# A change to a kernel

A Trainium2 kernel in raw Bass. Each change is traced through the code before it is run; then its result is given, and at the end why.

## The inputs

From the reference program:

~~~python
kernel_name = 'mk_decoder_preln_d1_seqx_r4_3ad1a2'
~~~

The reference program's inputs, by name, type and shape:

~~~text
x: float32 [4, 1024, 256]
ctx_1024: float32 [4, 77, 256]
mask_BxSxS2_ik1: int32 [4, 1024, 77]
L0_attn_Wq: float32 [256, 256]
L0_attn_bq: float32 [256]
L0_attn_Wk: float32 [256, 64]
L0_attn_bk: float32 [64]
L0_attn_Wv: float32 [256, 64]
L0_attn_bv: float32 [64]
L0_attn_Wo: float32 [256, 256]
L0_attn_bo: float32 [256]
L0_xattn_Wq: float32 [16, 256, 64]
L0_xattn_Wk: float32 [16, 256, 64]
L0_xattn_Wv: float32 [16, 256, 64]
L0_xattn_Wo: float32 [1024, 256]
L0_ffn_ln_scale: float32 [256]
L0_ffn_ln_bias: float32 [256]
L0_ffn_gate_w: float32 [8, 256]
L0_ffn_Wg: float32 [8, 256, 512]
L0_ffn_Wu: float32 [8, 256, 512]
L0_ffn_Wd: float32 [8, 512, 256]
L0_ffn_sWg: float32 [256, 512]
L0_ffn_sWu: float32 [256, 512]
L0_ffn_sWd: float32 [512, 256]
~~~

## The kernel

This version passes the check below. Parts that the changes do not touch are left out, as marked.

~~~python
import math
import concourse.bass as bass
from concourse import mybir
from contextlib import ExitStack
F32 = mybir.dt.float32
F32R = mybir.dt.float32r
BF16 = mybir.dt.bfloat16
I32 = mybir.dt.int32
U32 = mybir.dt.uint32
ALU = mybir.AluOpType
ACT = mybir.ActivationFunctionType
AX = mybir.AxisListType
P = 128
D = 256
KD = D // P
B = 4
S = 1024
TB = S // P
NT = B * TB
PRODUCTS = [(0, 0), (0, 1), (1, 0)]
LN_EPS = 1e-5
QUAD = 4
# ... lines 23 to 28 left out
NE = 8
TOP = 2
NTM = TOP * B * S // P + NE - 1
# ... lines 32 to 36 left out
HALF = 512
# ... lines 38 to 44 left out
def at(i, per, plus):
    return i * per + plus
def peeled(i, below):
    return isinstance(i, int) and i < below
def staggered(eng, n, lags, step):
    depth = max(lags) + 1
    low = depth + 1 + (depth + 1) % 2
    for s in range(low):
        step(lambda lag, s=s: (s - lag, (s - lag) % 2) if 0 <= s - lag < n else None)
# ... lines 54 to 58 left out
        step(lambda lag, s=s: (s - lag, (s - lag) % 2) if 0 <= s - lag < n else None)
# ... lines 60 to 67 left out
        for part, at_row in ((0, 0), (1, HD), (0, 2 * HD)):
# ... lines 69 to 75 left out
    X, ident, VA, q_parts, k_parts = T["X"], T["ident"], T["VA"], T["q_parts"], T["k_parts"]
# ... lines 77 to 79 left out
        def sem(name):
            return ctx.enter_context(nc.semaphore(name))
# ... lines 82 to 93 left out
        part = sb("part", [P, 2, 2, 3, HALF], F32R)
        psT = ctx.enter_context(nc.psum_tensor("psT", [P, 2, HALF], F32))
# ... lines 96 to 114 left out
        stored = T["q_stored"]
# ... lines 116 to 153 left out
            def step(quad):
                if t := quad(0):
                    i, e = t
                    pool.wait_ge(veps_done, at(i, 1, 1))
                    pool.tensor_tensor(rstd[:, e, :], var_eps[:, e, :], neg_half[:, :], ALU.pow).then_inc(rstd_done, 1)
                    pool.wait_ge(rstd_done, at(i, 1, 1))
# ... lines 160 to 251 left out
                def turn(q):
                    if t := quad(1):
                        i, e = t
                        pe.wait_ge(xn_done, at(i, QUAD, q + 1))
                        if not peeled(i, 1) or q >= 2:
                            pe.wait_ge(xnT_done, at(i, QUAD, q - 1))
                        for k in range(KD):
                            tr = pe.transpose(psT[:, q % 2, k * P:(k + 1) * P], xn[:, e, q, k * P:(k + 1) * P], ident[:, :])
                        tr.then_inc(tr_done, 1)
# ... lines 261 to 299 left out
        def sem(name):
            return ctx.enter_context(nc.semaphore(name))
# ... lines 302 to 332 left out
        def bank_of(slot, m):
            return (slot * 2 * NU + m) % RING
# ... lines 335 to 341 left out
            def load(i, slot):
                if not (isinstance(i, int) and i < SLOTS):
                    sp.wait_ge(pv_done, count(i, NC, -NC * (SLOTS - 1)))
                load_group(sp, T, i, slot)
            def rows(i, slot, half):
                sp.wait_ge(mt_done, 2 * i + half + 1)
                sp.dma_start(m_parts[i, half, :].rearrange("(u k n) -> k u n", k=4, n=32), max_parts_t[:, :]).then_inc(m_stored, 16)
                sp.wait_ge(m_stored, 16 * (2 * i + half + 1))
                for r in range(2):
                    sp.dma_start(QS.bitcast(F32)[r * ROWS + KQ:r * ROWS + KM, slot, :, half * HALF:(half + 1) * HALF],
                                 m_parts[i, half, :].rearrange("(j a r n) -> r j a n", j=2, r=2, n=HALF)[r]).then_inc(rows_set[half], 16)
# ... lines 353 to 500 left out
EARLY_TILES = 24
# ... lines 502 to 513 left out
    offset = T["place"]["QS"] + 4608
    for name, shape in (("wo_sb", [P, KD, D]), ("bo_sb", [P, D]), ("OT", [P, 2, NKV, P])):
        T[name] = nc.alloc_sbuf_tensor_at(name, shape, F32, offset=offset)
# ... lines 517 to 525 left out
def phase_self_out(nc, T):
    X, ident = T["X"], T["ident"]
    with ExitStack() as ctx:
        def sb(name, shape, dt=F32):
            return ctx.enter_context(nc.sbuf_tensor(name, shape, dt))
        def sem(name):
            return ctx.enter_context(nc.semaphore(name))
# ... lines 533 to 538 left out
        psR = ctx.enter_context(nc.psum_tensor("psR", [P, 2, HALF], F32))
        psU = ctx.enter_context(nc.psum_tensor("psU", [P, 2, HALF], F32))
        psY = ctx.enter_context(nc.psum_tensor("psY", [P, 2, HALF], F32))
# ... lines 542 to 547 left out
        y_done = sem("so_y_done")
# ... lines 549 to 552 left out
            def load(i, e):
                sp.wait_ge(rows_done, at(i, 1, -1))
                load_rows(sp, T, i, e)
# ... lines 556 to 569 left out
            def step(tile):
                if t := tile(2):
                    i, e = t
                    pe.wait_ge(turned_in, at(i, 1, 1))
                    if not peeled(i, 2):
                        pe.wait_ge(x_added, at(i, 1, -1))
                    for k in range(KD):
                        mm = pe.matmul(psY[:, e, 0:D], ONT[:, e, k, :], wo[:, k, :], start=(k == 0), stop=(k == KD - 1))
                    mm.then_inc(y_done, 1)
                if t := tile(1):
                    i, e = t
                    pe.wait_ge(norm_done, at(i, 1, 1))
                    if not peeled(i, 2):
                        pe.wait_ge(turned_in, at(i, 1, -1))
                    for k in range(KD):
                        mm = pe.transpose(psU[:, e, k * P:(k + 1) * P], ON[:, e, k * P:(k + 1) * P], ident[:, :])
                    mm.then_inc(turned, 1)
                if t := tile(0):
                    i, e = t
                    pe.wait_ge(sums_in[e], at(i - e, 8, 16))
                    if not peeled(i, 2):
                        pe.wait_ge(norm_done, at(i, 1, -1))
                    for g in range(NKV):
                        mm = pe.transpose(psR[:, e, g * P:(g + 1) * P], OT[:, e, g, :], ident[:, :])
                    mm.then_inc(rows_done, 1)
# ... lines 595 to 597 left out
            def step(tile):
                if t := tile(0):
                    i, e = t
                    rows = psR[:, e, :].rearrange("p (h r) -> p h r", r=VW)
                    dve.wait_ge(rows_done, at(i, 1, 1))
                    if not peeled(i, 2):
                        dve.wait_ge(norm_done, at(i, 1, -1))
                        dve.wait_ge(turned, at(i, 1, -1))
                    dve.reciprocal(recip[:, e, :], rows[:, :, HD]).then_inc(recip_done, 1)
                    dve.wait_ge(recip_done, at(i, 1, 1))
                    dve.tensor_tensor(ON[:, e, :].rearrange("p (h d) -> p h d", d=HD), rows[:, :, 0:HD],
                                      recip[:, e, :].rearrange("p (h a) -> p h a", a=1).to_broadcast([P, NH, HD]),
                                      ALU.mult).then_inc(norm_done, 1)
                if t := tile(2):
                    i, e = t
                    dve.wait_ge(y_done, at(i, 1, 1))
                    dve.wait_ge(bias_added, at(i, 1, 1))
                    dve.tensor_tensor(X[:, i, :], psY[:, e, 0:D], X[:, i, :], ALU.add).then_inc(x_added, 1)
# ... lines 616 to 618 left out
            def copy(i, e):
                act.wait_ge(turned, at(i, 1, 1))
                if not peeled(i, 2):
                    act.wait_ge(y_done, at(i, 1, -1))
                act.activation(ONT[:, e, :, :], psU[:, e, 0:D].rearrange("p (k n) -> p k n", k=KD), ACT.Copy).then_inc(turned_in, 1)
# ... lines 624 to 630 left out
    offset = T["context_from"] = (nc.sbuf_usable_end - sum(4 * math.prod(shape[1:]) for shape in sizes.values())) // 32 * 32
    T["cx_products"] = nc.alloc_sbuf_tensor_at("cx_products", [P, B, KD, NPK * P], F32, offset=offset)
    for name, shape in sizes.items():
        T[name] = nc.alloc_sbuf_tensor_at(name, shape, F32, offset=offset)
# ... lines 635 to 643 left out
        part = (n - 1) % KD
        rows = T[w].rearrange("(k p) n -> p k n", p=P)
        size = rows.shape[1] // KD
        eng.dma_start(T[name][:, part * size:(part + 1) * size, :], rows[:, part * size:(part + 1) * size, :]).then_inc(T["cx_in"], 16)
def phase_context(nc, T):
    ident, VO, mx_kept, mx_in = T["ident"], T["VO"], T["mx_kept"], T["mx_in"]
    KX, cx, cxT, wk, wq, wv, wo, VX, VT = (T[f"cx_{n}"] for n in ("keys", "rows", "turned", "wk", "wq", "wv", "wo", "values", "products"))
    with ExitStack() as ctx:
        def sem(name):
            return ctx.enter_context(nc.semaphore(name))
# ... lines 654 to 687 left out
        def _(pe):
# ... lines 689 to 692 left out
            def by_heads(u, w, x, done):
                r, k = divmod(u % UNITS, KD)
                for h in range(2):
                    rows = slice(h * XD, (h + 1) * XD)
# ... lines 697 to 748 left out
        def _(dve):
            def low(u):
                r, k = divmod(u, KD)
                dve.wait_ge(high_in, u + 1)
                dve.tensor_tensor(pair_columns(MA[:, :, 1, k, :], r), pair_banks(u), pair_columns(MA[:, :, 0, k, :], r),
                                  ALU.subtract).then_inc(low_in, 1)
# ... lines 755 to 764 left out
            for n in range(1, BACK, 2):
                dve.wait_ge(r_done, n + 1)
                to, source = back(n)
                dve.tensor_copy(to, source).then_inc(r_in[1], 1)
        @block.scalar
        def _(act):
# ... lines 771 to 784 left out
            for n in range(0, BACK, 2):
                act.wait_ge(r_done, n + 1)
                to, source = back(n)
                act.activation(to, source, ACT.Copy).then_inc(r_in[0], 1)
def phase_cross(nc, T):
    X, XF, LG, ident, MX, VO = T["X"], T["XF"], T["LG"], T["ident"], T["MX"], T["VO"]
    mx_kept, mx_in = T["mx_kept"], T["mx_in"]
    with ExitStack() as ctx:
        def sb(name, shape, dt=F32):
            return ctx.enter_context(nc.sbuf_tensor(name, shape, dt))
        def sem(name):
            return ctx.enter_context(nc.semaphore(name))
# ... lines 797 to 822 left out
        psY = ctx.enter_context(nc.psum_tensor("psYx", [P, 1, HALF], F32))
# ... lines 824 to 853 left out
        y_done, y_in = sem("x_y_done"), sem("x_y_in")
# ... lines 855 to 860 left out
        def _(sp):
# ... lines 862 to 866 left out
            def load(i):
                if i >= 2:
                    sp.wait_ge(s_in, 3 * (i - 2) + 3)
                sp.dma_start(mask[:, i % 2, :], mk[i, :, :]).then_inc(mask_in[i % 2], 16)
# ... lines 871 to 891 left out
        def _(pool):
# ... lines 893 to 896 left out
            def step(tile):
# ... lines 898 to 909 left out
                if (t := tile(L_E)) and isinstance(t[0], int) and t[0] < len(T["shared_split"]):
                    n = t[0]
                    high, low = T["shared_split"][n]
# ... lines 913 to 923 left out
        def _(pe):
            def step(tile):
                def scores(banks):
                    if t := tile(L_S):
# ... lines 928 to 930 left out
                        for n in banks:
                            first, heads = SBANKS[n]
# ... lines 933 to 994 left out
        def _(dve):
# ... lines 996 to 1011 left out
            def add_eps(n, t):
                i, e = t
                _, _, source, source_done, out, done = norm(n, e)
                dve.wait_ge(source_done, at(i, 1, 1))
                dve.tensor_scalar(out, source[:, 1:2], LN_EPS, None, ALU.add).then_inc(done, 1)
            def step(tile):
# ... lines 1018 to 1100 left out
        def _(act):
            def step(tile):
# ... lines 1103 to 1144 left out
FI = 512
KF = FI // P
TOPK_EPS = 1e-5
EARLY_TILES = 24
LATE = NT - EARLY_TILES
END = EARLY_TILES + NTM
NALL = END + LATE
COPIES = 6
COUNT_AT = 3
HOT_AT = 7
HOT = 4
NHOT = NT // HOT
COLS = HOT * TOP
SPLIT_FROM = HOT_AT + NHOT + 1
PIECES = [1, 1, 2, 1, 2, 2, 2, 1]
def shared_places(nc, T):
    offset = (nc.sbuf_usable_end - 24 * 1024) // 32 * 32
    T["shared_from"] = offset
    T["shared_split"], T["shared_raw"] = [], []
    for name, shape in (("swg", [P, KD, FI]), ("swu", [P, KD, FI]), ("swd", [P, KF, D])):
        size = 4 * shape[1] * shape[2]
        high = nc.alloc_sbuf_tensor_at(f"{name}_high", shape, F32R, offset=offset)
        low = nc.alloc_sbuf_tensor_at(f"{name}_low", shape, F32R, offset=offset + size)
# ... lines 1168 to 1170 left out
def expert_places(nc, T):
    T["split"] = []
    for weight, tokens in (("WG", "X"), ("WU", "XF")):
        high, low = (nc.alloc_sbuf_tensor_at(f"m_{place}_split", [P, NE, KD, FI], F32R, offset=T["place"][place])
                     for place in (tokens, weight))
        T["split"].append((T[weight], high, low))
def phase_ffn(nc, T):
    ident, LG, WD, tile_expert, slots, tokens = (T[k] for k in ("ident", "LG", "WD", "tile_expert", "slots", "tokens"))
    xf_rows, acc = T["xf_rows"], T["acc"]
    out = T["out"].rearrange("b s d -> (b s) d")
    first = EARLY_TILES * P
    SPLIT, SHARED = T["split"], T["shared_split"]
    swd_kept_rows = T["swd_kept"]
    with ExitStack() as ctx:
        def sb(name, shape, dt=F32):
            return ctx.enter_context(nc.sbuf_tensor(name, shape, dt))
        def sem(name):
            return ctx.enter_context(nc.semaphore(name))
        def psum(name, banks):
            return ctx.enter_context(nc.psum_tensor(name, [P, banks, HALF], F32))
        place = [T["place"]["WD"]]
        def table(name, shape, dt=F32):
            t = nc.alloc_sbuf_tensor_at(name, shape, dt, offset=place[0])
            place[0] += -(-4 * math.prod(shape[1:]) // 32) * 32
# ... lines 1195 to 1200 stand in the diff
        assert nc.sbuf_base <= T["shared_from"]
        psG, psU, psT, psH, psY = psum("m_psG", 2), psum("m_psU", 2), psum("m_psT", 1), psum("m_psH", 1), psum("m_psY", 2)
        A3 = [P, NT, NE]
        top = table("r_top", [P, NT])
        ex = table("r_ex", A3)
# ... lines 1206 to 1214 left out
        before = table("r_before", [P, P])
        ones = table("r_ones", [P, P])
        sums = table("r_sums", [P, 2, NT, NE])
        counts = table("r_counts", [P, NE])
        counts_i = table("r_counts_i", [P, NE], I32)
# ... lines 1220 to 1225 stand in the diff
        slot_i = table("r_slot_i", [P, NT, TOP], I32)
        weight = table("r_weight", [P, NT, TOP])
        token = table("r_token", [P, NT, TOP])
        tile_no = table("r_tile_no", [P, NTM])
        row_no = table("r_row_no", [P, P])
        pad_row = table("r_pad_row", [P, 1])
        pad = table("r_pad", [P, NTM])
# ... lines 1233 to 1242 stand in the diff
        ht_done, ht_high, ht_in = sem("m_ht_done"), sem("m_ht_high"), sem("m_ht_in")
        y_done, y_in = sem("m_y_done"), sem("m_y_in")
        added = sem("m_added")
        acc_in = [sem("m_acc_even"), sem("m_acc_odd")]
        stored = [sem("m_stored_even"), sem("m_stored_odd")]
        copied = sem("m_copied")
# ... lines 1249 to 1258 left out
        w_in, wd_in = sem("m_w_in"), sem("m_wd_in")
        w_high, w_low = sem("m_w_high"), sem("m_w_low")
        wd_high, wd_low = sem("m_wd_high"), sem("m_wd_low")
        swd_kept, swd_in = sem("m_swd_kept"), sem("m_swd_in")
        NCONST = 7
        block = ctx.enter_context(nc.Block())
        def shared(i):
            return isinstance(i, int) and (i < EARLY_TILES or i >= END)
        def number(i):
            return i if i < EARLY_TILES else i - NTM
        def of_slots(i):
# ... lines 1270 to 1284 stand in the diff
            return ap[:, :].rearrange("p (a n) -> p a n", a=1).to_broadcast([P, COLS, n])
        @block.sync
        def _(sp):
# ... lines 1288 to 1345 stand in the diff
        @block.gpsimd
        def _(pool):
            pool.memset(ones[:, :], 1.0).then_inc(const, 1)
            pool.wait_ge(const, 1)
            pool.affine_select(out=before[:, :], in_=ones[:, :], compare_op=ALU.is_gt, fill=0.0,
# ... lines 1351 to 1362 left out
            def gather(i):
                pool.wait_ge(t_done, i - 1)
                pool.indirect_dma_start(out=xt[:, i % 2, :], out_offset=None, in_=xf_rows,
                                        in_offset=bass.IndirectOffsetOnAxis(ap=tokens[:, of_slots(i):of_slots(i) + 1], axis=0)).then_inc(gathered[i % 2], 16)
            def add(i):
                pool.wait_ge(y_in, i + 1)
                if of_slots(i):
                    pool.wait_ge(added, 16 * of_slots(i))
                pool.indirect_dma_start(out=acc, out_offset=bass.IndirectOffsetOnAxis(ap=tokens[:, of_slots(i):of_slots(i) + 1], axis=0),
                                        in_=yt[:, i % 2, :], in_offset=None, compute_op=ALU.add).then_inc(added, 16)
            for q in range(NHOT):
                e = q % 2
                pool.wait_ge(hot_done, 2 * q + 2)
                pool.tensor_tensor(hot_tile[:, e, :, 1, :], hot_tile[:, e, :, 0, :], columns(weight, q, NTM), ALU.mult).then_inc(tile_hot, 1)
                pool.wait_ge(tile_hot, 2 * q + 1)
                pool.tensor_tensor(hot_tile[:, e, :, 0, :], hot_tile[:, e, :, 0, :], columns(token, q, NTM), ALU.mult).then_inc(tile_hot, 1)
            pool.wait_ge(slots_done, 5)
            gather(EARLY_TILES)
            for i in range(EARLY_TILES, END + 2):
                if i + 1 < END:
                    gather(i + 1)
                if i == EARLY_TILES + 2:
                    for e in range(2):
                        pool.wait_ge(stored[e], 16 * (EARLY_TILES // 2))
                if i >= EARLY_TILES + 2:
                    add(i - 2)
            pool.wait_ge(added, 16 * NTM)
        @block.tensor
# ... lines 1391 to 1445 stand in the diff
                    for k in range(KF):
                        for a, b in PRODUCTS:
                            mm = pe.matmul(psY[:, e_bank, 0:D], HL[a][:, e, k, :], SHARED[2][b][:, k, :],
                                           start=(k == 0 and (a, b) == PRODUCTS[0]), stop=(k == KF - 1 and (a, b) == PRODUCTS[-1]))
                    mm.then_inc(y_done, 1)
            def beside(s):
                if s == COUNT_AT:
                    pe.wait_ge(const, 2)
                    pe.wait_ge(chosen_done, 1)
                    flat = both[:, :, :].rearrange("p t e -> p (t e)")
                    pe.matmul(ps[:, 0, :, :].rearrange("p t e -> p (t e)"), before[:, :], flat, start=True, stop=True)
                    pe.matmul(ps[:, 1, :, :].rearrange("p t e -> p (t e)"), ones[:, :], flat, start=True, stop=True).then_inc(counted, 1)
                q = s - HOT_AT - 1
                if 0 <= q < NHOT:
                    pe.wait_ge(hot_done, 2 * q + 2)
                    pe.wait_ge(tile_hot, 2 * q + 2)
                    for c in range(COLS):
# ... lines 1463 to 1469 stand in the diff
                return ap.rearrange("p (t a) -> p t a", a=1).to_broadcast(A3)
            def over_t(ap):
                return ap.rearrange("p (a e) -> p a e", a=1).to_broadcast(A3)
            def route():
                n = [0]
# ... lines 1475 to 1480 left out
                dve.tensor_tensor(ex[:, :, :], LG[:, :, :], over_e(top[:, :]), ALU.subtract).then_inc(max_off, 1)
# ... lines 1482 to 1495 left out
                dve.tensor_tensor(both[:, :, :], chosen[:, 0, :, :], chosen[:, 1, :, :], ALU.add).then_inc(chosen_done, 1)
# ... lines 1497 to 1536 left out
                dve.scalar_tensor_tensor(slot_row[:, :, :], slot_tile[:, :, :], -float(P), slot_of[:, :, :], ALU.mult, ALU.add).then_inc(slots_done, 1)
# ... lines 1538 to 1541 left out
                dve.tensor_copy(tile_expert[:, :], expert[:, :]).then_inc(slots_done, 1)
            def one_hot(q):
# ... lines 1544 to 1548 left out
                dve.tensor_tensor(hot_tile[:, q % 2, :, 0, :], numbers(tile_no, NTM), columns(slot_tile, q, NTM), ALU.is_equal).then_inc(hot_done, 1)
            def slots_learn():
                dve.wait_ge(inverted, NHOT)
                dve.tensor_scalar(pad[:, :], inverse[:, 0:NTM], 0.0, pad_row[:, 0:1], ALU.is_equal, ALU.mult).then_inc(slots_done, 1)
                dve.tensor_copy(slots[:, :], inverse[:, NTM:2 * NTM]).then_inc(slots_done, 1)
                dve.wait_ge(slots_done, 4)
# ... lines 1555 to 1585 stand in the diff
                            dve.wait_ge(added, at(i, 16, -16 * (EARLY_TILES + 1)))
                        dve.tensor_scalar(yt[:, e, :], psY[:, e, 0:D], slots[:, bass.ds(of_slots(i), 1)], None, ALU.mult).then_inc(y_in, 1)
                    if has_parts(i):
# ... lines 1589 to 1594 stand in the diff
                    next(chain, None)
                if 0 <= s - HOT_AT < NHOT:
                    one_hot(s - HOT_AT)
                if s == SPLIT_FROM:
# ... lines 1599 to 1629 stand in the diff
                        act.wait_ge(slots_done, 5)
                        act.wait_ge(wd_in, 16 * NE)
                        act.wait_ge(swd_kept, 32)
                    x = act.value_load(tile_expert[0:1, bass.ds(of_slots(i) + 1, 1)], min_val=0, max_val=NE - 1)
                    act.wait_ge(y_done, at(i, 1, 1))
                    act.activation(SHARED[2][0][:, :, :], WD[:, x, :, :], ACT.Copy).then_inc(wd_high, 1)
            def beside(s):
                if s == 0:
                    act.wait_ge(max_off, 1)
                    act.activation(ex[:, :, :], ex[:, :, :], ACT.Exp).then_inc(exp_done, 1)
                x = s - SPLIT_FROM
# ... lines 1641 to 1649 stand in the diff
            return nc.dram_tensor(name, shape, dt, kind="Internal").ap()
        T["place"] = {}
        def sb(stack, name, shape, dt=F32):
            T["place"][name] = -(-nc.sbuf_base // 32) * 32
            T[name] = stack.enter_context(nc.sbuf_tensor(name, shape, dt))
        T["q_parts"] = dram("q_parts", [B, 2, NKV, GH, HD, S], F32)
# ... lines 1656 to 1661 left out
        T["mx_in"] = ctx.enter_context(nc.semaphore("mx_in"))
# ... lines 1663 to 1665 left out
        sb(ctx, "ident", [P, P])
        with ExitStack() as attention:
# ... lines 1668 to 1671 left out
            with ExitStack() as stacks:
                sb(stacks, "QS", [P, SLOTS, GH // 2, S], F32R)
                sb(stacks, "KS", [P, SLOTS, S], F32R)
                T["q_stored"] = [stacks.enter_context(nc.semaphore(f"q_stored_{e}")) for e in ("even", "odd")]
# ... lines 1676 to 1696 left out
            sb(experts, "WD", [P, NE, KF, D])
            expert_places(nc, T)
            phase_ffn(nc, T)
def kernel(**inputs):
# ... lines 1701 to 1703 left out
    def rows(name):
        return np.ascontiguousarray(inputs[name])
# ... lines 1706 to 1728 left out
    T = {name: nc.dram_tensor(f"in_{name}", a.shape, mybir.dt.from_np(a.dtype), kind="ExternalInput").ap()
         for name, a in arrays.items()}
# ... lines 1731 to 1734 left out
~~~

## The check

Each version is built for the chip and then run in the instruction-level simulator with its race detector on. The run must end, and the outputs must be finite and agree with the reference within bounds. A version can fail by a data race, a semaphore race, a deadlock, NaN or inf, wrong values, a read of memory that it has not written, or a refusal by the build. The simulator fills memory that was never written with NaN and refuses most reads of bytes that still belong to an earlier tile.

## Change 1, to the kernel above

~~~diff
--- before.py
+++ after.py
@@ -1195,6 +1195,7 @@
             return t
         xt = sb("m_x", [P, 2, D])
         xT = [sb(f"m_xT{part}", [P, 2, KD, P], F32R) for part in range(2)]
+        turned_at = nc.sbuf_base - 4 * 2 * 2 * KD * P
         SG = sb("m_silu", [P, 2, FI])
         HL = [sb(f"m_hT{part}", [P, 2, KF, P], F32R) for part in range(2)]
         yt = sb("m_y", [P, 3, D])
@@ -1220,6 +1221,7 @@
         tiles = table("r_tiles", [P, NE])
         ends = table("r_ends", [P, 2, NE])
         slot = table("r_slot", A3)
+        routed = place[0]
         slot_of = table("r_slot_of", [P, NT, TOP])
         slot_tile = table("r_slot_tile", [P, NT, TOP])
         slot_row = table("r_slot_row", [P, NT, TOP])
@@ -1233,10 +1235,15 @@
         token_f = table("r_token_f", [P, NTM])
         expert = table("r_expert", [P, NTM])
         hot_row = table("r_hot_row", [P, 2, COLS, P])
-        hot_tile = table("r_hot_tile", [P, 2, COLS, 2, NTM])
-        assert place[0] <= T["place"]["WD"] + 4 * NE * KF * D
+        hot_tile = nc.alloc_sbuf_tensor_at("r_hot_tile", [P, 2, COLS, 2, NTM], F32, offset=T["place"]["WD"])
+        assert T["place"]["WD"] + 4 * 2 * COLS * 2 * NTM <= routed
+        last_wd = T["place"]["WD"] + 4 * (NE - 1) * KF * D
+        assert place[0] <= last_wd
+        xq = [nc.alloc_sbuf_tensor_at(f"m_xq{part}", [P, KD, HALF], F32R, offset=offset) for part, offset in enumerate((turned_at, last_wd))]
+        late_sum = nc.alloc_sbuf_tensor_at("m_late", [P, LATE, D], F32, offset=T["place"]["WD"])
         ps = psY[:, 1, :].rearrange("p (k t e) -> p k t e", k=2, e=NE)
         inverse = psY[:, 1, 0:2 * NTM]
+        first_in = sem("m_first_in")
         x_in, gathered = [sem("m_x_even"), sem("m_x_odd")], [sem("m_gathered_even"), sem("m_gathered_odd")]
         t_done, t_high, t_in = sem("m_t_done"), sem("m_t_high"), sem("m_t_in")
         g_done, u_done, silu_done, h_done = sem("m_g_done"), sem("m_u_done"), sem("m_silu_done"), sem("m_h_done")
@@ -1270,15 +1277,26 @@
             return i - EARLY_TILES
         def has_parts(i):
             return not isinstance(i, int) or EARLY_TILES <= i + 1 < END
-        def steps(step, eng, beside=lambda s: None):
-            for s in range(EARLY_TILES + 4):
-                step(lambda lag, s=s: (s - lag, (s - lag) % 2) if s >= lag else None)
-                beside(s)
+        QUADS = [QUAD * c for c in range(EARLY_TILES // QUAD)] + [END + QUAD * c for c in range(LATE // QUAD)]
+        assert EARLY_TILES % QUAD == 0 and LATE % QUAD == 0 and KF == QUAD
+        def bank_of(q):
+            return (psY if q < 2 else psH)[:, 0, q % 2 * D:(q % 2 + 1) * D]
+        def turned_bank(i, q):
+            return psG[:, (i - q) % 2, 0:D] if q % 2 else psT[:, 0, 0:D]
+        def of_quad(q):
+            return slice(q * P, (q + 1) * P)
+        def whole(ap):
+            return ap.rearrange("p k n -> p (k n)")
+        def experts(t):
+            return t if t and not shared(t[0]) else None
+        def steps(step, eng):
+            for s in range(EARLY_TILES + 1, EARLY_TILES + 4):
+                step(lambda lag, s=s: (s - lag, (s - lag) % 2))
             with eng.Fori(EARLY_TILES // 2 + 2, END // 2) as j:
                 for e in range(2):
                     step(lambda lag, j=j, e=e: (j * 2 + (e - lag), (e - lag) % 2))
-            for s in range(END // 2 * 2, NALL + 2):
-                step(lambda lag, s=s: (s - lag, (s - lag) % 2) if s - lag < NALL else None)
+            for s in range(END // 2 * 2, END + 2):
+                step(lambda lag, s=s: (s - lag, (s - lag) % 2))
         def columns(ap, q, n):
             return ap[:, q * HOT:(q + 1) * HOT, :].rearrange("p t (c a) -> p (t c) a", a=1).to_broadcast([P, COLS, n])
         def numbers(ap, n):
@@ -1288,58 +1306,76 @@
             def rows(n):
                 return slice(n * P, (n + 1) * P)
             def load(i):
-                if i >= 2:
+                if i >= QUAD:
                     sp.wait_ge(t_done, i - 1)
                 sp.dma_start(xt[:, i % 2, :], xf_rows[rows(number(i)), :]).then_inc(x_in[i % 2], 16)
             def load_sum(n):
                 if n >= 3:
                     sp.wait_ge(stored[(n - 3) % 2], 16 * ((n - 3) // 2 + 1))
                 sp.dma_start(yt[:, n % 3, :], acc[rows(n), :]).then_inc(acc_in[n % 2], 16)
-            def store(i, to):
-                n = number(i)
-                sp.wait_ge(y_in, i + 1)
+            def store(n):
+                sp.wait_ge(y_in, n + 1)
                 if n >= 2:
                     sp.wait_ge(stored[n % 2], 16 * (n // 2))
-                sp.dma_start(to[rows(n), :], yt[:, n % 3, :]).then_inc(stored[n % 2], 16)
-            load(0)
-            load(1)
+                sp.dma_start(acc[rows(n), :], yt[:, n % 3, :]).then_inc(stored[n % 2], 16)
+                if n + 3 < EARLY_TILES:
+                    load_sum(n + 3)
+            def load_last_weights(x):
+                sp.dma_start(WD[:, x, :, :], T["Wd"][x, :, :].rearrange("(k p) n -> p k n", p=P)).then_inc(wd_in, 16)
+            def copy(n):
+                piece = slice(n * (first // COPIES), (n + 1) * (first // COPIES))
+                sp.dma_start(out[piece, :].rearrange("(p r) d -> p (r d)", p=P),
+                             acc[piece, :].rearrange("(p r) d -> p (r d)", p=P)).then_inc(copied, 16)
+            for i in range(2):
+                load(i)
+            for i in range(2):
+                sp.dma_start(SG[:, i, 0:D], xf_rows[rows(2 + i), :]).then_inc(first_in, 16)
+            for n in range(3):
+                load_sum(n)
+            for i in range(QUAD, QUAD + 2):
+                load(i)
             for part in range(2):
                 sp.dma_start(swd_kept_rows[part, :, :, :], SHARED[2][part].bitcast(F32)[:, :, :]).then_inc(swd_kept, 16)
-            for s in range(EARLY_TILES + 2):
-                if s + 2 < EARLY_TILES:
-                    load(s + 2)
+            for s in range(EARLY_TILES):
+                c, j = divmod(s, QUAD)
+                if c and j == 0:
+                    for q in range(QUAD):
+                        store(s - QUAD + q)
                 if s < NE:
                     for name in ("Wg", "Wu"):
                         sp.dma_start(T[name.upper()][:, s, :, :], T[name][s, :, :].rearrange("(k p) n -> p k n", p=P)).then_inc(w_in, 16)
-                if 0 <= s - SPLIT_FROM < NE:
+                if 0 <= s - SPLIT_FROM < NE - 1:
                     if s == SPLIT_FROM:
                         sp.wait_ge(slots_done, 5)
-                    sp.dma_start(WD[:, s - SPLIT_FROM, :, :],
-                                 T["Wd"][s - SPLIT_FROM, :, :].rearrange("(k p) n -> p k n", p=P)).then_inc(wd_in, 16)
-                if s >= 2:
-                    store(s - 2, acc)
-                if s < EARLY_TILES:
-                    load_sum(s)
-            for i in range(END, END + 3):
+                    load_last_weights(s - SPLIT_FROM)
+                if j == QUAD - 1 and c + 1 < EARLY_TILES // QUAD:
+                    for i in range(s + 3, s + 7):
+                        if i < EARLY_TILES:
+                            load(i)
+            sp.wait_ge(u_done, EARLY_TILES)
+            load_last_weights(NE - 1)
+            for n in range(EARLY_TILES - QUAD, EARLY_TILES):
+                store(n)
+            for i in range(END, END + QUAD):
                 load(i)
             sp.wait_ge(swd_kept, 32)
             sp.wait_ge(y_done, END)
             for part in range(2):
                 sp.dma_start(SHARED[2][part].bitcast(F32)[:, :, :], swd_kept_rows[part, :, :, :]).then_inc(swd_in, 16)
-            load(END + 3)
+            for i in range(END + QUAD, END + QUAD + 2):
+                load(i)
+            sp.wait_ge(wd_low, NTM)
             sp.wait_ge(added, 16 * NTM)
-            load_sum(EARLY_TILES)
-            load_sum(EARLY_TILES + 1)
+            sp.dma_start(late_sum[:, :, :], acc[first:NT * P, :].rearrange("(t p) d -> p t d", p=P)).then_inc(acc_in[0], 16)
+            for n in range(COPIES):
+                copy(n)
             for i in range(END, NALL):
-                if i + 4 < NALL:
-                    load(i + 4)
-                store(i, out)
-                if i + 2 < NALL:
-                    load_sum(number(i + 2))
-                if i - END < COPIES:
-                    piece = slice((i - END) * (first // COPIES), (i - END + 1) * (first // COPIES))
-                    sp.dma_start(out[piece, :].rearrange("(p r) d -> p (r d)", p=P),
-                                 acc[piece, :].rearrange("(p r) d -> p (r d)", p=P)).then_inc(copied, 16)
+                if i == END:
+                    for ahead in range(END + QUAD + 2, NALL):
+                        load(ahead)
+                n = number(i)
+                sp.wait_ge(y_in, i + 1)
+                sp.dma_start(out[rows(n), :], late_sum[:, n - EARLY_TILES, :]).then_inc(stored[n % 2], 16)
             sp.wait_ge(copied, 16 * COPIES)
             for e in range(2):
                 sp.wait_ge(stored[e], 16 * (NT // 2))
@@ -1391,55 +1427,109 @@
         def _(pe):
             def expert_of(i):
                 return pe.value_load(tile_expert[0:1, bass.ds(of_slots(i), 1)], min_val=0, max_val=NE - 1)
+            def turn(to, rows):
+                for k in range(KD):
+                    mm = pe.transpose(to[:, k * P:(k + 1) * P], rows[:, k * P:(k + 1) * P], ident[:, :])
+                mm.then_inc(t_done, 1)
+            def turn_slots(i, e):
+                pe.wait_ge(gathered[e], at(i - e, 8, 16 - 8 * EARLY_TILES))
+                pe.wait_ge(t_in, at(i, 1, 0))
+                turn(psT[:, 0, 0:D], xt[:, e, :])
+            def turn_tokens(i, q):
+                if i >= 2:
+                    pe.wait_ge(t_in, i - 1)
+                if q == 1 and i >= QUAD:
+                    pe.wait_ge(silu_done, i - 2)
+                if 2 <= i < QUAD:
+                    pe.wait_ge(first_in, 32)
+                    turn(turned_bank(i, q), SG[:, i - 2, 0:D])
+                else:
+                    n = number(i)
+                    pe.wait_ge(x_in[i % 2], 16 * (n // 2 + (n < QUAD)))
+                    turn(turned_bank(i, q), xt[:, i % 2, :])
+            def hidden(i, j):
+                pe.wait_ge(t_in, i - j + QUAD)
+                for n, (bank, done, read) in enumerate(((psG, g_done, silu_done), (psU, u_done, h_done))):
+                    if i >= 2:
+                        pe.wait_ge(read, i - 1)
+                    for k in range(KD):
+                        for a, b in PRODUCTS:
+                            mm = pe.matmul(bank[:, i % 2, :], SHARED[n][b][:, k, j * P:(j + 1) * P], xq[a][:, k, :],
+                                           start=(k == 0 and (a, b) == PRODUCTS[0]), stop=(k == KD - 1 and (a, b) == PRODUCTS[-1]))
+                    mm.then_inc(done, 1)
+            def last(i, j, tiles):
+                if tiles[0] == 0:
+                    pe.wait_ge(ht_in, i + 1)
+                    if j == 0:
+                        if i:
+                            pe.wait_ge(y_in, i)
+                        if i == END:
+                            pe.wait_ge(swd_in, 32)
+                for q in tiles:
+                    for a, b in PRODUCTS:
+                        mm = pe.matmul(bank_of(q), whole(HL[a][:, i % 2, :, :])[:, of_quad(q)], SHARED[2][b][:, j, :],
+                                       start=(j == 0 and q % 2 == 0 and (a, b) == PRODUCTS[0]), stop=(j == KF - 1 and q % 2 == 1 and (a, b) == PRODUCTS[-1]))
+                if tiles[-1] == QUAD - 1:
+                    mm.then_inc(y_done, 1)
+            def turn_ahead(ahead, tiles):
+                for q in tiles:
+                    if ahead == EARLY_TILES and q == 0:
+                        turn_slots(ahead, 0)
+                    elif ahead != EARLY_TILES and ahead < NALL:
+                        turn_tokens(ahead + q, q)
+            def quad(i0, ahead):
+                for j in range(KF):
+                    i = i0 + j
+                    hidden(i, j)
+                    if j == KF - 1:
+                        turn_ahead(ahead, (0, 1))
+                    if j:
+                        last(i - 1, j - 1, range(QUAD))
+                    if j == KF - 1:
+                        last(i, j, range(1))
+                        turn_ahead(ahead, (2, 3))
+                        last(i, j, range(1, QUAD))
+                    beside(i)
             def step(tile):
-                if tile(1) and not shared(tile(1)[0]):
-                    if peeled(tile(1)[0], EARLY_TILES + 1):
+                if t := experts(tile(1)):
+                    if peeled(t[0], EARLY_TILES + 1):
                         pe.wait_ge(slots_done, 5)
-                    expert = expert_of(tile(1)[0])
-                if t := tile(2):
+                    expert = expert_of(t[0])
+                if t := experts(tile(2)):
                     i, e = t
                     pe.wait_ge(h_done, at(i, 1, 1))
-                    if not peeled(i, 1):
-                        pe.wait_ge(ht_in, at(i, 1, 0))
+                    pe.wait_ge(ht_in, at(i, 1, 0))
+                    if peeled(i, EARLY_TILES + 1):
+                        pe.wait_ge(y_in, EARLY_TILES)
                     for k in range(KF):
                         mm = pe.transpose(psH[:, 0, k * P:(k + 1) * P], SG[:, e, k * P:(k + 1) * P], ident[:, :])
                     mm.then_inc(ht_done, 1)
-                if t := tile(1):
+                if t := experts(tile(1)):
                     i, e = t
                     if isinstance(i, int) and i == EARLY_TILES:
                         pe.wait_ge(w_low, 2 * NE)
                     pe.wait_ge(t_in, at(i, 1, 1))
                     for n, (bank, done, read) in enumerate(((psG, g_done, silu_done), (psU, u_done, h_done))):
-                        if not peeled(i, 2):
-                            pe.wait_ge(read, at(i, 1, -1))
+                        pe.wait_ge(read, at(i, 1, -1))
                         for k in range(KD):
                             for a, b in PRODUCTS:
-                                w = SHARED[n][b][:, k, :] if shared(i) else SPLIT[n][1 + b][:, expert, k, :]
-                                mm = pe.matmul(bank[:, e, :], xT[a][:, e, k, :], w, start=(k == 0 and (a, b) == PRODUCTS[0]),
-                                               stop=(k == KD - 1 and (a, b) == PRODUCTS[-1]))
+                                mm = pe.matmul(bank[:, e, :], xT[a][:, e, k, :], SPLIT[n][1 + b][:, expert, k, :],
+                                               start=(k == 0 and (a, b) == PRODUCTS[0]), stop=(k == KD - 1 and (a, b) == PRODUCTS[-1]))
                         mm.then_inc(done, 1)
                 if t := tile(0):
                     i, e = t
-                    if shared(i):
-                        pe.wait_ge(x_in[e], 16 * (number(i) // 2 + 1))
+                    if experts(t):
+                        turn_slots(i, e)
                     else:
-                        pe.wait_ge(gathered[e], at(i - e, 8, 16 - 8 * EARLY_TILES))
-                    if not peeled(i, 1):
-                        pe.wait_ge(t_in, at(i, 1, 0))
-                    for k in range(KD):
-                        mm = pe.transpose(psT[:, 0, k * P:(k + 1) * P], xt[:, e, k * P:(k + 1) * P], ident[:, :])
-                    mm.then_inc(t_done, 1)
-                if t := tile(2):
-                    i, e = t
-                    if not shared(i):
-                        pe.wait_ge(wd_low, at(i, 1, 1 - EARLY_TILES))
-                    elif i == END:
-                        pe.wait_ge(swd_in, 32)
+                        for q in range(2 * (i - END), 2 * (i - END) + 2):
+                            turn_tokens(END + q, q)
+                if t := experts(tile(2)):
+                    i, e = t
+                    pe.wait_ge(wd_low, at(i, 1, 1 - EARLY_TILES))
                     pe.wait_ge(ht_in, at(i, 1, 1))
                     if peeled(i, EARLY_TILES + 1):
                         e_bank = 0
-                        if i:
-                            pe.wait_ge(y_in, i)
+                        pe.wait_ge(y_in, i)
                     else:
                         e_bank = e
                         pe.wait_ge(y_in, at(i, 1, -1))
@@ -1463,7 +1553,11 @@
                         mm = pe.matmul(inverse, hot_row[:, q % 2, c, :], hot_tile[:, q % 2, c, :, :].rearrange("p v n -> p (v n)"),
                                        start=(q == 0 and c == 0), stop=(q == NHOT - 1 and c == COLS - 1))
                     mm.then_inc(inverted, 1)
-            steps(step, pe, beside)
+            turn_ahead(0, range(QUAD))
+            for i0 in QUADS:
+                if i0 == END:
+                    steps(step, pe)
+                quad(i0, i0 + QUAD)
         @block.vector
         def _(dve):
             def over_e(ap):
@@ -1555,31 +1649,67 @@
                 dve.scalar_tensor_tensor(token_f[:, :], inverse[:, 0:NTM], float(NT * P), pad[:, :], ALU.add, ALU.add).then_inc(hot_done, 1)
                 dve.wait_ge(hot_done, 2 * NHOT + 1)
                 dve.tensor_copy(tokens[:, :], token_f[:, :]).then_inc(slots_done, 1)
+            def turned_slots(i, e):
+                dve.wait_ge(t_high, at(i, 1, 1))
+                dve.tensor_tensor(xT[1][:, e, :, :], psT[:, 0, 0:D].rearrange("p (k n) -> p k n", n=P), xT[0][:, e, :, :],
+                                  ALU.subtract).then_inc(t_in, 1)
+            def turned_tokens(i, q):
+                dve.wait_ge(t_high, i + 1)
+                dve.tensor_tensor(xq[1][:, :, of_quad(q)], turned_bank(i, q).rearrange("p (k n) -> p k n", n=P),
+                                  xq[0][:, :, of_quad(q)], ALU.subtract).then_inc(t_in, 1)
+            def gated(i, e):
+                dve.wait_ge(silu_done, at(i, 1, 1))
+                dve.wait_ge(u_done, at(i, 1, 1))
+                dve.tensor_tensor(SG[:, e, :], psU[:, e, :], SG[:, e, :], ALU.mult).then_inc(h_done, 1)
+            def low(i):
+                dve.wait_ge(ht_high, i + 1)
+                dve.tensor_tensor(whole(HL[1][:, i % 2, :, :]), SG[:, i % 2, :], whole(HL[0][:, i % 2, :, :]), ALU.subtract).then_inc(ht_in, 1)
+            def take_in(i0, tiles):
+                dve.wait_ge(y_done, i0 + QUAD)
+                for q in tiles:
+                    n = number(i0 + q)
+                    if i0 < EARLY_TILES:
+                        dve.wait_ge(acc_in[n % 2], 16 * (n // 2 + 1))
+                        to = yt[:, n % 3, :]
+                    else:
+                        dve.wait_ge(acc_in[0], 16 * (EARLY_TILES // 2 + 1))
+                        to = late_sum[:, n - EARLY_TILES, :]
+                    dve.tensor_tensor(to, bank_of(q), to, ALU.add).then_inc(y_in, 1)
+            def turned_ahead(ahead, tiles):
+                for q in tiles:
+                    if ahead == EARLY_TILES and q == 0:
+                        turned_slots(ahead, 0)
+                    elif ahead != EARLY_TILES and ahead < NALL:
+                        turned_tokens(ahead + q, q)
+            def quad(i0, before, ahead):
+                for j in range(KF):
+                    i = i0 + j
+                    if j == 0 and before is not None:
+                        take_in(before, range(QUAD - 1))
+                    gated(i, i % 2)
+                    if j == KF - 1:
+                        turned_ahead(ahead, (0, 1))
+                    low(i)
+                    if j == 0 and before is not None:
+                        take_in(before, range(QUAD - 1, QUAD))
+                    if j == KF - 1:
+                        turned_ahead(ahead, (2, 3))
+                    beside(i)
             def step(tile):
-                if t := tile(2):
+                if t := experts(tile(2)):
                     i, e = t
                     dve.wait_ge(ht_high, at(i, 1, 1))
                     dve.tensor_tensor(HL[1][:, e, :, :], psH[:, 0, :].rearrange("p (k n) -> p k n", n=P), HL[0][:, e, :, :],
                                       ALU.subtract).then_inc(ht_in, 1)
-                if t := tile(1):
-                    i, e = t
-                    dve.wait_ge(silu_done, at(i, 1, 1))
-                    dve.wait_ge(u_done, at(i, 1, 1))
-                    dve.tensor_tensor(SG[:, e, :], psU[:, e, :], SG[:, e, :], ALU.mult).then_inc(h_done, 1)
+                if t := experts(tile(1)):
+                    gated(*t)
                 if t := tile(0):
-                    i, e = t
-                    dve.wait_ge(t_high, at(i, 1, 1))
-                    dve.tensor_tensor(xT[1][:, e, :, :], psT[:, 0, 0:D].rearrange("p (k n) -> p k n", n=P), xT[0][:, e, :, :],
-                                      ALU.subtract).then_inc(t_in, 1)
+                    if experts(t):
+                        turned_slots(*t)
                 if t := tile(2):
                     i, e = t
-                    dve.wait_ge(y_done, at(i, 1, 1))
-                    if shared(i):
-                        n = number(i)
-                        bank = 0 if i < EARLY_TILES else e
-                        dve.wait_ge(acc_in[n % 2], 16 * (n // 2 + 1))
-                        dve.tensor_tensor(yt[:, n % 3, :], psY[:, bank, 0:D], yt[:, n % 3, :], ALU.add).then_inc(y_in, 1)
-                    else:
+                    if experts(t):
+                        dve.wait_ge(y_done, at(i, 1, 1))
                         if peeled(i, EARLY_TILES + 2):
                             dve.wait_ge(stored[(i - 3) % 2], 16 * ((i - 3) // 2 + 1))
                         else:
@@ -1589,6 +1719,9 @@
                         x = dve.value_load(tile_expert[0:1, bass.ds(of_slots(i) + 1, 1)], min_val=0, max_val=NE - 1)
                         dve.wait_ge(wd_high, at(i, 1, 2 - EARLY_TILES))
                         dve.tensor_tensor(SHARED[2][1][:, :, :], WD[:, x, :, :], SHARED[2][0][:, :, :], ALU.subtract).then_inc(wd_low, 1)
+                if (t := tile(0)) and not experts(t):
+                    for q in range(2 * (t[0] - END), 2 * (t[0] - END) + 2):
+                        turned_tokens(END + q, q)
             chain = route()
             def beside(s):
                 for _ in range(PIECES[s] if s < len(PIECES) else 0):
@@ -1599,31 +1732,71 @@
                     slots_learn()
                 x = s - SPLIT_FROM
                 if 0 <= x < NE:
-                    for m, (w, high, low) in enumerate(SPLIT):
+                    for m, (w, high, small) in enumerate(SPLIT):
                         dve.wait_ge(w_high, 2 * x + m + 1)
-                        dve.tensor_tensor(low[:, x, :, :], w[:, x, :, :], high[:, x, :, :], ALU.subtract).then_inc(w_low, 1)
-            steps(step, dve, beside)
+                        dve.tensor_tensor(small[:, x, :, :], w[:, x, :, :], high[:, x, :, :], ALU.subtract).then_inc(w_low, 1)
+            turned_ahead(0, range(QUAD))
+            for i0 in QUADS:
+                if i0 == END:
+                    take_in(EARLY_TILES - QUAD, range(QUAD))
+                    steps(step, dve)
+                quad(i0, i0 - QUAD if i0 not in (0, END) else None, i0 + QUAD)
+            take_in(NALL - QUAD, range(QUAD))
         @block.scalar
         def _(act):
+            def turned_slots(i, e):
+                act.wait_ge(t_done, at(i, 1, 1))
+                act.wait_ge(u_done, EARLY_TILES if peeled(i, EARLY_TILES + 1) else at(i, 1, -1))
+                act.activation(xT[0][:, e, :, :], psT[:, 0, 0:D].rearrange("p (k n) -> p k n", n=P), ACT.Copy).then_inc(t_high, 1)
+            def turned_tokens(i, q):
+                act.wait_ge(t_done, i + 1)
+                if i >= QUAD:
+                    act.wait_ge(u_done, i - q)
+                act.activation(xq[0][:, :, of_quad(q)], turned_bank(i, q).rearrange("p (k n) -> p k n", n=P),
+                               ACT.Copy).then_inc(t_high, 1)
+            def turned_ahead(ahead, tiles):
+                for q in tiles:
+                    if ahead == EARLY_TILES and q == 0:
+                        turned_slots(ahead, 0)
+                    elif ahead != EARLY_TILES and ahead < NALL:
+                        turned_tokens(ahead + q, q)
+            def quad(i0, ahead):
+                for j in range(KF):
+                    i = i0 + j
+                    act.wait_ge(g_done, i + 1)
+                    if i >= 2:
+                        act.wait_ge(ht_in, i - 1)
+                    act.activation(SG[:, i % 2, :], psG[:, i % 2, :], ACT.Silu).then_inc(silu_done, 1)
+                    if j == KF - 1:
+                        turned_ahead(ahead, (0, 1))
+                    act.wait_ge(h_done, i + 1)
+                    if i >= 2:
+                        act.wait_ge(y_done, i - 1)
+                    act.activation(whole(HL[0][:, i % 2, :, :]), SG[:, i % 2, :], ACT.Copy).then_inc(ht_high, 1)
+                    if j == KF - 1:
+                        turned_ahead(ahead, (2, 3))
+                    beside(i)
             def step(tile):
-                if t := tile(2):
-                    i, e = t
-                    act.wait_ge(ht_done, at(i, 1, 1))
-                    if not peeled(i, 2):
-                        act.wait_ge(y_done, at(i, 1, -1))
+                if t := experts(tile(2)):
+                    i, e = t
+                    act.wait_ge(ht_done, at(i, 1, 1 - EARLY_TILES))
+                    act.wait_ge(y_done, at(i, 1, -1))
                     act.activation(HL[0][:, e, :, :], psH[:, 0, :].rearrange("p (k n) -> p k n", n=P), ACT.Copy).then_inc(ht_high, 1)
-                if t := tile(1):
+                if t := experts(tile(1)):
                     i, e = t
                     act.wait_ge(g_done, at(i, 1, 1))
-                    if not peeled(i, 2):
-                        act.wait_ge(ht_done, at(i, 1, -1))
+                    if peeled(i, EARLY_TILES + 2):
+                        act.wait_ge(ht_in, i - 1)
+                    else:
+                        act.wait_ge(ht_done, at(i, 1, -1 - EARLY_TILES))
                     act.activation(SG[:, e, :], psG[:, e, :], ACT.Silu).then_inc(silu_done, 1)
                 if t := tile(0):
                     i, e = t
-                    act.wait_ge(t_done, at(i, 1, 1))
-                    if not peeled(i, 2):
-                        act.wait_ge(u_done, at(i, 1, -1))
-                    act.activation(xT[0][:, e, :, :], psT[:, 0, 0:D].rearrange("p (k n) -> p k n", n=P), ACT.Copy).then_inc(t_high, 1)
+                    if experts(t):
+                        turned_slots(i, e)
+                    else:
+                        for q in range(2 * (i - END), 2 * (i - END) + 2):
+                            turned_tokens(END + q, q)
                 if (t := tile(2)) and has_parts(t[0]):
                     i, e = t
                     if peeled(i, EARLY_TILES):
@@ -1641,9 +1814,13 @@
                 if 0 <= x < NE:
                     if x == 0:
                         act.wait_ge(w_in, 16 * 2 * NE)
-                    for w, high, low in SPLIT:
+                    for w, high, small in SPLIT:
                         act.activation(high[:, x, :, :], w[:, x, :, :], ACT.Copy).then_inc(w_high, 1)
-            steps(step, act, beside)
+            turned_ahead(0, range(QUAD))
+            for i0 in QUADS:
+                if i0 == END:
+                    steps(step, act)
+                quad(i0, i0 + QUAD)
 def decoder_layer(nc, T):
     with ExitStack() as ctx:
         def dram(name, shape, dt):
~~~

### Trace

1. The diff, in order.
 - Adds `turned_at`, `routed` and `last_wd`. `hot_tile` moves to WD's start, `xq[0]` goes over both `xT`, `xq[1]` over WD[7], and `late_sum` over WD[0..1]. Adds `first_in`.
 - Adds `QUADS`, `bank_of` and `turned_bank`; `steps` is cut to the expert range.
 - SP: x loads run ahead, sums are preloaded, stores go in groups of four, the last WD loads late, the late sums come in one DMA.
 - PE, DVE and ACT: shared tiles run as quads (512 tokens wide) with psG/psU, psT or psG for turns, and psY[0] and psH for outputs. Waits on `ht_done` shift by 24.

2. Numbers: NTM = 71, END = 95, NALL = 103, SPLIT_FROM = 16. QUADS is 0,4,...,20,95,99. `steps` gives s = 25..27, then 28..93, then 94..96. Tile 24 is turned in quad 20, tile 25 at s=25, and tile 94 finishes at s=96. No tile is skipped.

3. Do the quad shapes compute the right thing? `hidden` puts 128 hidden units on partitions and 512 tokens on one full bank. `last` takes 128 token columns of `HL` against `SHARED[2][b][:, j, :]` and sums over j=0..3. In each output bank only q even, j=0, first product has start. The start clears the bank's bits, so q odd overwrites its own columns first and then adds. The sums are right.

4. Turn banks. For ahead=4, q=1 goes to psG[0], last used by tile 2: `silu_done >= i-2` = 3 covers it. q=3 waits `t_in >= 6`, tile 5 read. For END, tile 96 uses psG[1]: `silu_done >= 94` covers tile 93. psT for tile 95 waits only `t_in >= 94`, although tile 94 also used psT. PE's own `hidden` of tile 94 waited `t_in >= 95` just before, so that is closed.

5. `xq[0]` and `xT`: the two `xT` take 2048 B each, and `xq[0]` takes 2·512·4 = 4096 B. Tile 24's write waits `u_done` 24. Tile 95's waits `u_done >= 95`. Readers are finished on both changeovers.

6. Space under WD: `hot_tile` is 2·8·2·71·4 = 9088 B. The tables from `slot_of` to `hot_row` sum to 1536+288+512+32+3·288+8192 = 11424 B. The old assertion gave routed ≤ 32768−20512 = 12256, so `place[0]` ≤ 23680, under 28672. The lower bound `9088 <= routed` rests partly on left-out tables: 5408 B are printed. `chosen` and `both`, by their use, suggest 3072 more. The rest and the last uses of the overlapped tables are not visible.

7. `xq[1]` against WD[7]: the last weight waits `u_done` 24. At s=95 DVE reads `WD[:, x]` for tile 94, then writes `xq[1]`. There is no wait on `wd_low` 71 between them. It is the same engine, and the Trainium skill's page on the VectorE says the next op does not start until the pipe empties after a held-off op, while un-held ones can start earlier. This remains a lesser suspicion: a write after a read on one in-order queue, and ACT's read is covered by `wd_high`.

8. `late_sum` waits `wd_low >= 71`. `has_parts` is true for i=23..93, giving 71 increments. It also waits `added`, and `acc_in[0]` then reaches 16·13, which `take_in` asks for. The count matches.

9. x loads. x_in[0] receives tiles 0,4,6,...; tile 4 wants 16·2, which is correct. `load(4)` waits `t_done >= 3`, so tile 0's wait is already met. Tile 95 has n=24 and x_in[1]: 11 earlier loads plus one make 12, as asked. Each load comes after the previous same-parity tile has been turned.

10. Deadlock check. SP at s=3 loads 6..9; `load(9)` needs `t_done` 8, which quad 0's j=3 supplies using 6 and 7. At s=4 `store(0)` waits `y_in` 1, and `load_sum(3)` follows. DVE takes tiles 0..2, then tile 3 waits on that load. At s=16 SP stores 12..15 before it waits on `slots_done`, so DVE reaches `beside(16)`. PE's `beside(3)` needs `const` from GpSimd, and DVE work fed by earlier PE instructions. For tiles 101 and 102, the loads are issued before any late `y_in` wait. No cycle appears.

11. Sum loads. The new prologue is `for n in range(3): load_sum(n)`. For n<3 there is no wait, and each does `.then_inc(acc_in[n % 2], 16)`. So the DMAs for n=0 (into yt[0]) and n=2 (into yt[2]) are in flight together on `acc_in[0]`. DVE's `take_in(0, ...)` for n=0 waits `acc_in[0] >= 16`. Can another increment meet it? The Trainium skill's DMA page says that completion is not FIFO per issuing engine, and that two DMAs in flight sharing one semaphore can let the first's wait pass early.

12. Does some other wait separate them? Before the diff, `load_sum(2)` stood after `store(0, acc)`, whose `y_in >= 1` followed the DVE wait on `acc_in[0] >= 16`. That store wait used to separate them; now SP has no such wait. DVE's prior wait `y_done >= 4` names neither DMA. The intervening quad makes landing likely in time.

13. Does it recur? `load_sum(3)` follows `y_in >= 1` and `stored[0] >= 16`. Tile 1's wait `acc_in[1] >= 16` may still be pending on DVE. Likewise `load_sum(4)` needs tile 1 taken and stored, while tile 2's wait for 32 on `acc_in[0]` may be open. By contrast `store` explicitly waits `stored[n % 2] >= 16 * (n // 2)` before reusing its semaphore. The guard present for stores is missing for the sums.

14. `first_in`: both DMAs are waited as a total of 32, so no partial wait exists. SG is overwritten by silu(0) only after `g_done` 1, behind the turns. The late stores are waited only as totals.

15. Weighing: the `acc_in` sharing arises in the prologue on every schedule. The wait for 16 can likely be met by increments of DMA 0 or DMA 2, which no wait on SP orders. The first such wait comes in quad 4, before the `xq[1]` question of step 7. Values would probably be right in time, yet a detector that follows ordering should report a semaphore race. The forecast is a semaphore race on `acc_in`.

Verdict before the run: it fails with a semaphore race (chance of passing: 32 in 100).

### Result

The version failed with a data race.

~~~text
RaceCondition: Single-core race (core 0)
WRITE(m_xq1_15205) without proper synchronization with prior op READ(WD) which is DVE instruction #2616, but this WRITE is only synchronized with DVE instructions through #2613.
Prior Instruction I-18440 : DVE TensorTensor out=[dt.float32r@swd_low_12027_set:[[1024, 128], [1, 1024]]] in=[dt.float32@WD_set:R[DVE_tmp_18445][[8192, 128], [1, 1024]], dt.float32r@swd_high_12026_set:[[1024, 128], [1, 1024]]] op=AluOpType.subtract  update:S[m_wd_low]++1
Current Instruction I-18448 : DVE TensorTensor wait:S[m_t_high]>=96 out=[dt.float32r@m_xq1_15205_set:[[1024, 128], [512, 2], [1, 128]]] in=[dt.float32@m_psT_set:[[512, 128], [1, 256]], dt.float32r@m_xq0_15204_set:[[1024, 128], [512, 2], [1, 128]]] op=AluOpType.subtract  update:S[m_t_in]++1
~~~

## Trying a fix

Step 7 named this pair: `xq[1]`, the message's `m_xq1_15205`, lies on WD[7]. DVE #2616 is the register-indexed `WD[:, x]` read for tile 94, and the write behind `m_t_high` >= 96 is tile 95's. It needs `wd_low` at NTM beforehand. Steps 11 to 13's unordered `acc_in` loads also receive the missing guard.

~~~diff
--- before.py
+++ after.py
@@ -1313,4 +1313,6 @@
                 if n >= 3:
                     sp.wait_ge(stored[(n - 3) % 2], 16 * ((n - 3) // 2 + 1))
+                if n >= 2:
+                    sp.wait_ge(acc_in[n % 2], 16 * (n // 2))
                 sp.dma_start(yt[:, n % 3, :], acc[rows(n), :]).then_inc(acc_in[n % 2], 16)
             def store(n):
@@ -1721,4 +1723,5 @@
                         dve.tensor_tensor(SHARED[2][1][:, :, :], WD[:, x, :, :], SHARED[2][0][:, :, :], ALU.subtract).then_inc(wd_low, 1)
                 if (t := tile(0)) and not experts(t):
+                    dve.wait_ge(wd_low, NTM)
                     for q in range(2 * (t[0] - END), 2 * (t[0] - END) + 2):
                         turned_tokens(END + q, q)
~~~

At s=95 DVE has already issued the subtraction for i=93, the 71st increment of `wd_low`, so the wait can be met and orders the read before the `xq[1]` write. Each sum load now waits only for earlier loads of its own parity, all issued before it, so no cycle arises. The remaining risk is a fault in the late quads, which this run had not reached; their counts, recounted from printed lines, match. Chance of passing: 86 in 100.

The patched version passed the check.

The run confirms that `dve.wait_ge(wd_low, NTM)` cures the reported race and that the late quads pass; the patched version was not run on a chip. The `acc_in` hunk was never tested alone, and the failing run had passed those waits unreported; it costs `load_sum(2)` its overlap with load 0. The forecast's "waits only for earlier loads of its own parity" is false: from n=3 `load_sum` also waits on `stored`.

## Why change 1 failed

The deciding rule comes from the message: queue order on DVE does not order a read with a later overlapping write; a wait or an explicit drain must. Before the change DVE wrote its turned low parts to `xT[1]`, which shares no bytes with WD, so no such wait was needed.

Whether a chip would show harm is not shown by these runs: the Trainium skill's VectorE page measures stale same-engine reads after writes, and this pair is a write after a read.

The trace in hindsight. Step 7 found the pair and the missing wait, then ranked it as "a write after a read on one in-order queue". It assumed that queue order would satisfy the detector. The printed code argues otherwise: in `phase_self_out` DVE waits on its own count with `dve.wait_ge(norm_done, at(i, 1, -1))` before `dve.reciprocal` overwrites `recip[:, e, :]`, which its own earlier multiply read. The step itself noted that un-held instructions can start earlier, so what it quoted from the VectorE page gave no ground for the lower rank.

Step 4's conclusion about psT holds, but the wait for `t_in` 95 that it places in `hidden` stands in PE's `step`, in the expert products of tile 94.

Steps 11 to 13 made `acc_in` the forecast. In the failing version `load_sum(0)` and `load_sum(2)` are both unwaited and both add 16 to `acc_in[0]`, while DVE waits for 16. The failing run went past that wait to tile 95 without a report; why is not shown. By the DMA page, two DMAs in flight on one semaphore can be a risk on a chip, and the patched version puts a wait before each later sum load.

To carry over. When a new buffer is laid over bytes that the same engine reads shortly before, require an explicit drain between the two or a wait that is ordered after that read's completion, either directly or through another engine that itself waited for it.
